# A change to a kernel

A Trainium2 kernel in raw Bass. Each change is traced through the code before it is run; then its result is given, and at the end why.

## The inputs

From the reference program:

~~~python
kernel_name = 'mk_xattn_ffn_d2_seqx_r8_ea6d0d'
~~~

The reference program's inputs, by name, type and shape:

~~~text
x: float32 [128, 64, 128]
ctx_1024: float32 [128, 64, 128]
L0_xattn_wq: float32 [128, 128]
L0_xattn_wk: float32 [128, 128]
L0_xattn_wv: float32 [128, 128]
L0_xattn_wo: float32 [128, 128]
L0_xattn_rel_bias: float32 [32, 16]
L0_ffn_gate_w: float32 [15, 128]
L0_ffn_fc1_w: float32 [15, 256, 128]
L0_ffn_fc1_b: float32 [15, 256]
L0_ffn_geglu_mult: float32 [15, 128]
L0_ffn_fc2_w: float32 [15, 128, 128]
L0_ffn_fc2_b: float32 [15, 128]
L0_ffn_s_fc1_w: float32 [512, 128]
L0_ffn_s_fc1_b: float32 [512]
L0_ffn_s_geglu_mult: float32 [256]
L0_ffn_s_fc2_w: float32 [128, 256]
L0_ffn_s_fc2_b: float32 [128]
L1_xattn_wq: float32 [16, 128, 8]
L1_xattn_bq: float32 [16, 8]
L1_xattn_wk: float32 [16, 128, 8]
L1_xattn_bk: float32 [16, 8]
L1_xattn_wv: float32 [16, 128, 8]
L1_xattn_bv: float32 [16, 8]
L1_xattn_wo: float32 [128, 128]
L1_xattn_bo: float32 [128]
L1_ffn_gate_w: float32 [16, 128]
L1_ffn_w_gate_up: float32 [16, 128, 128]
L1_ffn_w_down: float32 [16, 64, 128]
L1_ffn_shared_w_gate: float32 [352, 128]
L1_ffn_shared_w_up: float32 [352, 128]
L1_ffn_shared_w_down: float32 [128, 352]
L1_ffn_shared_gate_w: float32 [1, 128]
~~~

## The kernel

This version passes the check below. Parts that the changes do not touch are left out, as marked.

~~~python
import math
from contextlib import ExitStack
import numpy as np
import concourse.bass as bass
from concourse import mybir
ALU = mybir.AluOpType
ACT = mybir.ActivationFunctionType
AX = mybir.AxisListType
F32 = mybir.dt.float32
F32R = mybir.dt.float32r
U32 = mybir.dt.uint32
P = 128
B, S, D = 128, 64, 128
H, DH = 16, 8
HQ, HJ = 4, 4
NC = 4
TOK = B * S
TILES = TOK // P
HP = H // 2
AT = 2
AN = AT * P
AG = TILES // AT
FT = 4
# ... lines 24 to 33 left out
NBUCKET = 32
def add(k, n):
    return k + n if n else k
def at_least(engine, sem, value):
    if isinstance(value, int) and value <= 0:
        return
    engine.wait_ge(sem, value)
# ... lines 41 to 48 left out
    def times(self, per, extra=0):
        return add(self.k * (2 * per), per * self.u + extra)
# ... lines 51 to 61 left out
class Memory:
    def __init__(self, nc, ctx):
# ... lines 64 to 68 left out
        self.bias = sb("bias", [P, H * S])
        self.rel = sb("rel", [NBUCKET, H])
        self.buckets = sb("buckets", [NBUCKET, 2 * S - 1])
        self.stage = sb("stage", [P, max(NB) * P])
        self.wq, self.wk, self.wv, self.wo = (sb(n, [P, D]) for n in ("wq", "wk", "wv", "wo"))
        self.bqk = sb("bqk", [P, 2])
        self.bv, self.bo = sb("bv", [P, D]), sb("bo", [P, D])
        self.x = sb("x", [P, 2, AT, D])
        self.ctx = sb("ctx", [P, 2, AT, D])
        self.xn = sb("xn", [P, 2, AT, D])
        self.xres = sb("xres", [P, 2, AT, D])
        self.xnew = sb("xnew", [P, 2, AT, D])
        self.st = sb("st", [P, FT, 6])
        self.mv = sb("mv", [P, FT, 2])
        self.veps = sb("veps", [P, FT])
        self.rstd = sb("rstd", [P, FT])
        self.xcT = sb("xcT", [P, 2 * AN])
        self.qk = sb("qk", [P, 2, 2 * AN], F32R)
        self.kstage = sb("kstage", [P, HJ, AN], F32R)
        self.qst = sb("qst", [P, 2, HJ * AT, 2, P], F32R)
        self.kst = sb("kst", [P, 2, HQ, HJ, AN], F32R)
        self.vst = sb("vst", [P, 2, 2 * AT * HP, 32])
        self.probs = sb("probs", [P, 2, H * S])
        self.rowmax = sb("rowmax", [P, 2, H])
        self.probsT = sb("probsT", [P, 2, 4 * P])
        self.o_sb = sb("o_sb", [P, 2 * AN])
        self.rden = sb("rden", [P, AT * HP, 2])
        self.onorm = sb("onorm", [P, AN])
        self.oT = sb("oT", [P, AN])
        nb = max(NB)
        self.wg = [sb(f"wg{i}", [P, nb, P], F32R) for i in range(2)]
        self.wu = [sb(f"wu{i}", [P, nb, P], F32R) for i in range(2)]
        self.wd = [sb(f"wd{i}", [P, nb, P], F32R) for i in range(2)]
        self.b2 = [sb(f"b2{i}", [ROWS, D], F32R) for i in range(2)]
        self.stack = self.wd[1][:, 0:4 * HJ, :].rearrange("p (i c j) m -> p i c j m", i=2, c=2)
        self.sel = sb("sel", [ROWS, max(NCOMB), P], F32R)
        self.bgu = sb("bgu", [P, 2, nb])
        self.mult = sb("mult", [P, nb])
        self.gateT = sb("gateT", [P, max(LOGITS)])
        def ps(name, banks):
            return ctx.enter_context(nc.psum_tensor(name, [P, banks * 512], F32))
        self.banks = [ps(f"bank{i}", n) for i, n in enumerate((2, 2, 1, 1, 1, 1))]
def constants(nc, mem, dram, sem):
    loaded, bias_summed, bias_ready, zeroed, values_set = (
        sem[n] for n in ("const_loaded", "bias_summed", "bias_ready", "zeroed", "values_set"))
    BIAS_FIRST = 40
    def sync(sp):
        sp.dma_start(mem.rel[:], dram["rel_bias"]).then_inc(loaded, 16)
        sp.dma_start(mem.buckets[:], dram["buckets"]).then_inc(loaded, 16)
        sp.dma_start(mem.ident[:], dram["ident"]).then_inc(loaded, 16)
        sp.dma_start(mem.iota[:], dram["iota"]).then_inc(loaded, 16)
    def tensor(pe, part):
        pe.wait_ge(loaded, 64)
        keys = range(BIAS_FIRST) if part == 0 else range(BIAS_FIRST, S)
        for s in keys:
            for b in range(2):
                last = nc.tensor.matmul(mem.banks[0][b * S:(b + 1) * S, s * H:(s + 1) * H],
                                        mem.buckets[:, S - 1 - s:2 * S - 1 - s], mem.rel[:], start=True, stop=True)
        last.then_inc(bias_summed, 1)
    def scalar(act):
        act.wait_ge(bias_summed, 2)
        nc.scalar.copy(mem.bias[:].rearrange("p (h s) -> p h s", h=H),
                       mem.banks[0][:, :].rearrange("p (s h) -> p h s", h=H)).then_inc(bias_ready, 1)
    def gpsimd(pool):
        nc.gpsimd.memset(mem.minus_half[:], -0.5).then_inc(zeroed, 1)
        nc.gpsimd.memset(mem.kst[:].bitcast(F32), 0.0).then_inc(zeroed, 1)
        nc.gpsimd.memset(mem.qst[:].bitcast(F32), 0.0).then_inc(zeroed, 1)
        pool.wait_ge(zeroed, 1)
    def vector(dve):
        nc.vector.memset(mem.vst[:], 0.0).then_inc(values_set, 1)
        dve.wait_ge(values_set, 1)
        for h2 in range(2):
            nc.vector.memset(mem.vst[h2 * S:(h2 + 1) * S, :, :, 16 + 8 * h2:24 + 8 * h2], 1.0)\
                .then_inc(values_set, 1)
        dve.wait_ge(values_set, 3)
    return dict(sync=sync, tensor=tensor, scalar=scalar, gpsimd=gpsimd, vector=vector)
def attention(nc, sem, once, mem, dram, layer, x_dram, out_dram, x_ready, beside):
    BASE = layer * (AG // 2)
    w_loaded, w_scaled = sem("w_loaded"), sem("w_scaled")
    x_loaded, ctx_loaded, res_loaded, stored = ([sem(f"{n}{u}") for u in range(2)] for n in
                                                ("x_loaded", "ctx_loaded", "res_loaded", "stored"))
    k_spread = [sem(f"k_spread{u}") for u in range(2)]
    stack_ready, stacked, k_staged, q_placed = sem("stack_ready"), sem("stacked"), sem("k_staged"), sem("q_placed")
    stats, ln_scale, ln_chain, xn_ready = sem("stats"), sem("ln_scale"), sem("ln_chain"), sem("xn_ready")
    tr_done, xcT_ready = sem("tr_done"), sem("xcT_ready")
# ... lines 154 to 160 stand in the diff
    scores, pT_ps, o_ps, tp_v, qk_ps, tail = mem.banks
    WEIGHTS = (5, 5 + 8)[layer]
    xt = x_dram.rearrange("(g t p) d -> p g t d", t=AT, p=P)
    ct = dram["ctx"].rearrange("(g t p) d -> p g t d", t=AT, p=P)
    ot = out_dram.rearrange("(g t p) d -> p g t d", t=AT, p=P)
    def group_of(ap, turn):
        g = turn.times(1, -layer * AG)
        if isinstance(g, int):
            return ap[:, g, :, :]
        return ap[:, bass.ds(g, 1), :, :].rearrange("p a t d -> p (a t) d")
    def exists(turn):
        return not isinstance(turn.k, int) or 0 <= turn.times(1, -2 * BASE) < AG
    def run_steps(engine, step, name, part):
        if part == 0:
            step(Turn(BASE, 0) + -3)
            step(Turn(BASE, 0) + -2)
            beside(name, engine, -2)
            return
        for n in range(-1, 2):
            step(Turn(BASE, 0) + n)
            beside(name, engine, n)
        with engine.Fori(BASE + 1, BASE + AG // 2 - 2) as k:
            step(Turn(k, 0))
            step(Turn(k, 1))
        for n in range(AG - 4, AG + 2):
            step(Turn(BASE, 0) + n)
            beside(name, engine, n)
    def opening(turn):
        return layer == 0 and isinstance(turn.k, int) and turn.times(1) == 0
    def sync(sp, part):
        def load_x(h):
            at_least(sp, xn_ready, h.times(1, -1))
            stand_alone(sp, mem)
            sp.dma_start(mem.x[:, h.u], group_of(xt, h)).then_inc(x_loaded[h.u], 16)
        def load_ctx(h):
            at_least(sp, tr_done, h.times(1, -1))
            stand_alone(sp, mem)
            sp.dma_start(mem.ctx[:, h.u], group_of(ct, h)).then_inc(ctx_loaded[h.u], 16)
        def load_res(h):
            at_least(sp, added, h.times(1, -1))
            stand_alone(sp, mem)
            sp.dma_start(mem.xres[:, h.u], group_of(xt, h)).then_inc(res_loaded[h.u], 16)
        def spread_keys(h):
            if opening(h):
                sp.wait_ge(once["zeroed"], 2)
            at_least(sp, k_staged, h.times(2, 2))
            stand_alone(sp, mem)
            at_least(sp, scores_done, h.times(2 * AT, -2 * AT))
            stand_alone(sp, mem)
            for h4 in range(HQ):
                rows = slice(32 * h4, 32 * h4 + 32)
                sp.dma_start(mem.kst[rows, h.u, h4, :, :].bitcast(F32), mem.kstage[rows, :, :].bitcast(F32))\
                    .then_inc(k_spread[h.u], 16)
        def store(h):
            at_least(sp, added, h.times(1, 1))
            stand_alone(sp, mem)
            sp.dma_start(group_of(ot, h), mem.xnew[:, h.u]).then_inc(stored[h.u], 16)
        def load_weights():
            for n, t in (("wq", mem.wq), ("wk", mem.wk), ("wv", mem.wv), ("wo", mem.wo)):
                sp.dma_start(t[:], dram[f"{n}{layer}"]).then_inc(w_loaded, 16)
            if layer:
                sp.dma_start(mem.bqk[:], dram["bqk"]).then_inc(w_loaded, 16)
                sp.dma_start(mem.bv[:], dram["bv"].to_broadcast([P, D])).then_inc(w_loaded, 16)
                sp.dma_start(mem.bo[:], dram["bo"].to_broadcast([P, D])).then_inc(w_loaded, 16)
            sp.dma_start(mem.stage[:, 0:4 * HJ * P], dram["stack"]).then_inc(w_loaded, 16)
        if part == 0 and layer:
            for s, v in x_ready["first"]:
                sp.wait_ge(s, v)
        if part == 1 and layer:
            for s, v in x_ready["all"]:
                sp.wait_ge(s, v)
        if part == 0:
            load_weights()
        def step(g):
            if exists(g + 3):
                load_x(g + 3)
                load_ctx(g + 3)
            if exists(g + 1):
                spread_keys(g + 1)
            if exists(g + -2):
                store(g + -2)
            if exists(g):
                load_res(g)
        run_steps(sp, step, "sync", part)
    def tensor(pe, part):
        def transposes(h):
            at_least(pe, xn_ready, h.times(1, 1))
            at_least(pe, ctx_loaded[h.u], h.loads(1))
            at_least(pe, v_ready, h.times(1))
            for t in range(AT):
                nc.tensor.transpose(tp_v[:, t * P:(t + 1) * P], mem.xn[:, h.u, t, :], mem.ident[:])
            for t in range(AT):
                last = nc.tensor.transpose(tp_v[:, AN + t * P:AN + (t + 1) * P], mem.ctx[:, h.u, t, :], mem.ident[:])
            last.then_inc(tr_done, 1)
        def project_qk(h):
            at_least(pe, xcT_ready, h.times(1, 1))
            at_least(pe, q_placed, h.times(2))
            nc.tensor.matmul(qk_ps[:, 0:AN], mem.wq[:], mem.xcT[:, 0:AN], start=True, stop=True)
            nc.tensor.matmul(qk_ps[:, AN:2 * AN], mem.wk[:], mem.xcT[:, AN:2 * AN], start=True, stop=True)\
                .then_inc(qk_done, 1)
        def stack(h, n):
            if n == 0:
                at_least(pe, qk_hi, h.times(1, 1))
                at_least(pe, qk_lo, h.times(1, 1))
            elif n < 3:
                at_least(pe, k_staged, h.times(2, n))
            else:
                at_least(pe, q_placed, h.times(2, 1))
            i = 1 - n // 2
            for jj in range(2):
                out = qk_ps[:, jj * AN:(jj + 1) * AN]
                for part in range(2):
                    last = nc.tensor.matmul(out, mem.stack[:, i, part, 2 * (n % 2) + jj, :],
                                            mem.qk[:, part, i * AN:(i + 1) * AN], start=(part == 0), stop=(part == 1))
            last.then_inc(stacked, 1)
        def project_v(h):
            at_least(pe, xcT_ready, h.times(1, 1))
            for b in range(2 * AT):
                for h2 in range(2):
                    last = nc.tensor.matmul(tp_v[h2 * S:(h2 + 1) * S, b * 64:(b + 1) * 64],
                                            mem.xcT[:, AN + b * S:AN + (b + 1) * S],
                                            mem.wv[:, h2 * 64:(h2 + 1) * 64], start=True, stop=True)
            last.then_inc(v_done, 1)
        def score(g, t, halves=(0, 1)):
            if opening(g) and t == 0:
                pe.wait_ge(once["bias_ready"], 1)
            at_least(pe, q_placed, g.times(2, 2))
            at_least(pe, k_spread[g.u], g.loads(HQ))
            for half in halves:
                at_least(pe, shifted if layer else scores_read, g.times(2 * AT, 2 * t - 1 + half))
                for j in range(half * HJ // 2, (half + 1) * HJ // 2):
                    for b in range(2):
                        last = nc.tensor.matmul(scores[:, j * 256:(j + 1) * 256], mem.qst[:, g.u, j * AT + t, b, :],
                                                mem.kst[:, g.u, :, j, t * P + b * S:t * P + (b + 1) * S],
                                                start=(b == 0), stop=(b == 1))
                last.then_inc(scores_done, 1)
        def transpose_probs(g, t):
            at_least(pe, exp_done, g.times(AT, t + 1))
            for half in range(2):
                at_least(pe, pT_ready, g.times(2 * AT, 2 * t - 1 + half))
                for i in range(4):
                    hp = 4 * half + i
                    last = nc.tensor.transpose(pT_ps[:, hp * P:(hp + 1) * P],
                                               mem.probs[:, t, hp * P:(hp + 1) * P], mem.ident[:])
                last.then_inc(pT_done, 1)
        def values(g, t):
            at_least(pe, pT_ready, g.times(2 * AT, 2 * t + 2))
            at_least(pe, v_ready, g.times(1, 1))
            if t == 0:
                at_least(pe, o_ready, g.times(1))
            for hp in range(HP):
                col = t * 256 + (hp // 4) * P
                for b in range(2):
                    last = nc.tensor.matmul(o_ps[32 * (hp % 4):32 * (hp % 4) + 32, col + b * S:col + (b + 1) * S],
                                            mem.vst[:, g.u, (2 * t + b) * HP + hp, :],
                                            mem.probsT[:, hp // 4, (hp % 4) * P + b * S:(hp % 4) * P + (b + 1) * S],
                                            start=True, stop=True)
            last.then_inc(pv_done, 1)
        def back_o(g):
            at_least(pe, o_ready, g.times(1, 1))
            at_least(pe, added, g.times(1))
            for i in range(2 * AT):
                last = nc.tensor.transpose(tail[:, i * P:(i + 1) * P], mem.o_sb[:, i * P:(i + 1) * P], mem.ident[:])
            last.then_inc(oT_back, 1)
        def transpose_o(g):
            at_least(pe, normed, g.times(1, 1))
            for t in range(AT):
                last = nc.tensor.transpose(tail[:, t * P:(t + 1) * P], mem.onorm[:, t * P:(t + 1) * P], mem.ident[:])
            last.then_inc(oT_done, 1)
        def project_o(g):
            at_least(pe, oT_ready, g.times(1, 1))
            for t in range(AT):
                last = nc.tensor.matmul(tail[:, AN + t * P:AN + (t + 1) * P], mem.oT[:, t * P:(t + 1) * P],
                                        mem.wo[:], start=True, stop=True)
            last.then_inc(y_done, 1)
        if part:
            pe.wait_ge(w_loaded, 16 * WEIGHTS)
            pe.wait_ge(stack_ready, layer + 1)
            if layer:
                pe.wait_ge(w_scaled, 2)
        def step(g):
            if exists(g + 1):
                project_qk(g + 1)
            if exists(g):
                score(g, 0)
            if exists(g + -2):
                transpose_o(g + -2)
            if exists(g + -1):
                transpose_probs(g + -1, 1)
            if exists(g + -2):
                project_o(g + -2)
            if exists(g + 1):
                stack(g + 1, 0)
                project_v(g + 1)
            if exists(g):
                score(g, 1, [0])
            if exists(g + 1):
                stack(g + 1, 1)
            if exists(g + -1):
                values(g + -1, 1)
            if exists(g + 1):
                stack(g + 1, 2)
            if exists(g):
                score(g, 1, [1])
            if exists(g + 1):
                stack(g + 1, 3)
            if exists(g):
                transpose_probs(g, 0)
            if exists(g + 2):
                transposes(g + 2)
            if exists(g + -1):
                back_o(g + -1)
            if exists(g):
                values(g, 0)
        run_steps(pe, step, "tensor", part)
    def scalar(act, part):
        def copy_xcT(h):
            at_least(act, tr_done, h.times(1, 1))
            at_least(act, v_done, h.times(1))
            nc.scalar.copy(mem.xcT[:], tp_v[:]).then_inc(xcT_ready, 1)
        def split_high(h):
            at_least(act, qk_done, h.times(1, 1))
            at_least(act, stacked, h.times(4))
            if layer:
                nc.scalar.activation(mem.qk[:, 0, 0:AN], qk_ps[:, 0:AN], ACT.Identity, bias=mem.bqk[:, 0:1])
                nc.scalar.activation(mem.qk[:, 0, AN:2 * AN], qk_ps[:, AN:2 * AN], ACT.Identity,
                                     bias=mem.bqk[:, 1:2]).then_inc(qk_hi, 1)
            else:
                nc.scalar.copy(mem.qk[:, 0, :], qk_ps[:]).then_inc(qk_hi, 1)
        def stage_keys(h, n):
            at_least(act, stacked, h.times(4, n + 1))
            p = h + -1
            if n == 0 and not (isinstance(p.k, int) and p.k < 0):
# ... lines 394 to 400 stand in the diff
            for half in range(2):
                at_least(act, pT_done, g.times(2 * AT, 2 * t + half + 1))
                nc.scalar.copy(mem.probsT[:, half, :], pT_ps[:, half * 512:(half + 1) * 512]).then_inc(pT_ready, 1)
        def copy_o(g):
            at_least(act, pv_done, g.times(AT, AT))
            at_least(act, oT_back, g.times(1))
            nc.scalar.copy(mem.o_sb[:], o_ps[:]).then_inc(o_ready, 1)
        def copy_oT(g):
            at_least(act, oT_done, g.times(1, 1))
            at_least(act, y_done, g.times(1))
            nc.scalar.copy(mem.oT[:], tail[:, 0:AN]).then_inc(oT_ready, 1)
        if part:
            act.wait_ge(w_loaded, 16 * WEIGHTS)
            nc.scalar.copy(mem.stack.rearrange("p i c j m -> p (i c j m)"), mem.stage[:, 0:4 * HJ * P])\
                .then_inc(stack_ready, 1)
        def place_queries(h, n):
            if opening(h):
                act.wait_ge(once["zeroed"], 3)
            at_least(act, stacked, h.times(4, 3 + n))
            at_least(act, scores_done, h.times(2 * AT, -2 * AT))
            src = qk_ps[:].rearrange("p (m b s) -> p m b s", b=2, s=S)
            for b in range(2):
                last = nc.scalar.copy(mem.qst[:, h.u, 2 * AT * n:2 * AT * (n + 1), b, b * S:(b + 1) * S],
                                      src[:, :, b, :])
            last.then_inc(q_placed, 1)
        def step(g):
            if exists(g + 1):
                split_high(g + 1)
            if exists(g + -2):
                copy_oT(g + -2)
            if exists(g + -1):
                copy_pT(g + -1, 1)
            if exists(g + 1):
                stage_keys(g + 1, 0)
                stage_keys(g + 1, 1)
            if exists(g) and layer:
                exponentials(g, 0)
            if exists(g + 1):
                place_queries(g + 1, 0)
            if exists(g) and not layer:
                exponentials(g, 0)
            if exists(g + -1):
                copy_o(g + -1)
            if exists(g + 1):
                place_queries(g + 1, 1)
            if exists(g):
                copy_pT(g, 0)
            if exists(g + 2):
                copy_xcT(g + 2)
            if exists(g):
                exponentials(g, 1)
        run_steps(act, step, "scalar", part)
    def vector(dve, part):
        def layer_norm_stats(h):
            at_least(dve, x_loaded[h.u], h.loads(1))
            at_least(dve, xn_ready, h.times(1))
            for t in range(AT):
                last = nc.vector.bn_stats(mem.st[:, t, :], mem.x[:, h.u, t, :])
            last.then_inc(ln_chain, 1)
            dve.wait_ge(ln_chain, h.times(1, 1))
            stand_alone(dve, mem)
            for t in range(AT):
                last = nc.vector.bn_aggr(mem.mv[:, t, :], mem.st[:, t, :])
            last.then_inc(stats, 1)
        def split_low(h):
            at_least(dve, qk_hi, h.times(1, 1))
            hi = mem.qk[:, 0, :].bitcast(F32)
            if layer:
                for i in range(2):
                    part = slice(i * AN, (i + 1) * AN)
                    last = nc.vector.scalar_tensor_tensor(mem.qk[:, 1, part], qk_ps[:, part], mem.bqk[:, i:i + 1],
                                                          hi[:, part], ALU.add, ALU.subtract)
            else:
                last = nc.vector.tensor_tensor(mem.qk[:, 1, :], qk_ps[:], hi, ALU.subtract)
            last.then_inc(qk_lo, 1)
        def halves(tile, half):
            return tile.rearrange("p (k h s) -> p k h s", k=2, s=S)[:, half]
        def add_bias(g, t, half):
            if opening(g):
                dve.wait_ge(once["bias_ready"], 1)
            at_least(dve, scores_done, g.times(2 * AT, 2 * t + half + 1))
            at_least(dve, pT_done, g.times(2 * AT, 2 * t - 2))
            cols = slice(half * 512, (half + 1) * 512)
            nc.vector.tensor_tensor(mem.probs[:, t, cols], scores[:, cols], mem.bias[:, cols], ALU.add)\
                .then_inc(scores_read, 1)
        def row_max(g, t, half):
            n = g.times(2 * AT, 2 * t + half + 1)
            if layer:
                at_least(dve, scores_done, n)
                at_least(dve, pT_done, g.times(2 * AT, 2 * t - 2))
                raw = halves(scores[:, :], half)
            else:
                dve.wait_ge(scores_read, n)
                raw = halves(mem.probs[:, t, :], half)
            nc.vector.tensor_reduce(mem.rowmax[:, t, half * H // 2:(half + 1) * H // 2], raw, AX.X, ALU.max)\
                .then_inc(max_ready, 1)
# ... lines 497 to 504 stand in the diff
            for h2 in range(2):
                part = slice(h2 * S, (h2 + 1) * S)
                src = tp_v[part, 0:AN].rearrange("p (b n d) -> p b n d", b=2 * AT, n=HP)
                to = mem.vst[part, h.u, :, h2 * DH:(h2 + 1) * DH].rearrange("p (b n) d -> p b n d", b=2 * AT)
                if layer:
                    bias = mem.bv[part, h2 * 64:(h2 + 1) * 64].rearrange("p (n d) -> p n d", n=HP)
                    last = nc.vector.tensor_tensor(to, src, bias.unsqueeze(1).to_broadcast([S, 2 * AT, HP, DH]), ALU.add)
                else:
                    last = nc.vector.tensor_copy(to, src)
            last.then_inc(v_ready, 1)
        def divide(g):
            at_least(dve, oT_back, g.times(1, 1))
            back = tail[:, :].rearrange("p (n k h d) -> p n k h d", n=AT * HP, k=2, h=2)
            nc.vector.reciprocal(mem.rden[:], back[:, :, 1, :, 0]).then_inc(rden_ready, 1)
            dve.wait_ge(rden_ready, g.times(1, 1))
            at_least(dve, oT_done, g.times(1))
            nc.vector.tensor_tensor(mem.onorm[:].rearrange("p (n h d) -> p n h d", n=AT * HP, h=2),
                                    back[:, :, 0, :, :], mem.rden[:].unsqueeze(3).to_broadcast([P, AT * HP, 2, DH]),
                                    ALU.mult).then_inc(normed, 1)
        def add_residual(g):
            at_least(dve, y_done, g.times(1, 1))
            if layer:
                at_least(dve, res_biased, g.times(1, 1 - AG))
            else:
                at_least(dve, res_loaded[g.u], g.loads(1))
            p = g + -2
            if not (isinstance(p.k, int) and p.k < 0):
                at_least(dve, stored[p.u], p.loads(1))
            nc.vector.tensor_tensor(mem.xnew[:, g.u].rearrange("p t d -> p (t d)"), tail[:, AN:2 * AN],
                                    mem.xres[:, g.u].rearrange("p t d -> p (t d)"), ALU.add).then_inc(added, 1)
        if layer and part == 0:
            dve.wait_ge(w_loaded, 16 * WEIGHTS)
            nc.vector.tensor_scalar(mem.wq[:], mem.wq[:], float(DH) ** -0.5, None, ALU.mult).then_inc(w_scaled, 1)
            nc.vector.tensor_scalar(mem.bqk[:, 0:1], mem.bqk[:, 0:1], float(DH) ** -0.5, None, ALU.mult)\
                .then_inc(w_scaled, 1)
            dve.wait_ge(w_scaled, 2)
        def soften(g, t):
            for half in range(2):
                if not layer:
                    add_bias(g, t, half)
# ... lines 545 to 551 stand in the diff
                layer_norm_stats(g + 2)
            if exists(g + 1):
                split_low(g + 1)
            if exists(g):
                soften(g, 0)
            if exists(g + 1):
                place_values(g + 1)
            if exists(g + -2):
                add_residual(g + -2)
            if exists(g):
                soften(g, 1)
            if exists(g + -1):
                divide(g + -1)
        run_steps(dve, step, "vector", part)
    def gpsimd(pool, part):
        def ln_scales(h):
            at_least(pool, stats, h.times(1, 1))
            at_least(pool, xn_ready, h.times(1))
            stand_alone(pool, mem)
            nc.gpsimd.tensor_scalar(mem.veps[:, 0:AT], mem.mv[:, 0:AT, 1], EPS, None, ALU.add).then_inc(pool_chain, 1)
            pool.wait_ge(pool_chain, h.times(1, 1))
            nc.gpsimd.tensor_tensor(mem.rstd[:, 0:AT], mem.veps[:, 0:AT], mem.minus_half[:, 0:AT], ALU.pow)\
                .then_inc(ln_scale, 1)
        def normalise(h):
            at_least(pool, ln_scale, h.times(1, 1))
            stand_alone(pool, mem)
            at_least(pool, tr_done, h.times(1, -1))
            stand_alone(pool, mem)
            for t in range(AT):
                last = nc.gpsimd.tensor_scalar(mem.xn[:, h.u, t, :], mem.x[:, h.u, t, :], mem.mv[:, t, 0:1],
                                               mem.rstd[:, t:t + 1], ALU.subtract, ALU.mult)
            last.then_inc(xn_ready, 1)
        def shift(g, t, half):
            at_least(pool, max_ready, g.times(2 * AT, 2 * t + half + 1))
            part = mem.probs[:, t, half * 512:(half + 1) * 512].rearrange("p (h s) -> p h s", s=S)
            top = mem.rowmax[:, t, half * H // 2:(half + 1) * H // 2]
            nc.gpsimd.tensor_tensor(part, part, top.unsqueeze(2).to_broadcast([P, H // 2, S]), ALU.subtract)\
                .then_inc(shifted, 1)
        def bias_residual(g):
            at_least(pool, res_loaded[g.u], g.loads(1))
            nc.gpsimd.tensor_tensor(mem.xres[:, g.u], mem.xres[:, g.u],
                                    mem.bo[:].unsqueeze(1).to_broadcast([P, AT, D]), ALU.add).then_inc(res_biased, 1)
        pool_chain = gp_chain
        if layer and part == 0:
            pool.wait_ge(w_loaded, 16 * WEIGHTS)
        def step(g):
            if exists(g + 2):
                ln_scales(g + 2)
                normalise(g + 2)
# ... lines 601 to 609 stand in the diff
            "first": [(stored[u], 16 * (BASE + 2)) for u in range(2)],
            "normalised": (xn_ready, 2 * BASE + AG)}
    return dict(sync=sync, tensor=tensor, scalar=scalar, vector=vector, gpsimd=gpsimd), done
def feed_forward(nc, ctx, mem, dram, layer, x_dram, out_dram, x_ready, beside):
    L = f"f{layer}_"
    def sem(name):
        return ctx.enter_context(nc.semaphore(L + name))
    def sb(name, shape, dt=F32):
        return mem_ff(name, shape, dt)
    def mem_ff(name, shape, dt):
        if name not in mem.ff:
            mem.ff[name] = mem.ctx_stack.enter_context(nc.sbuf_tensor("ff_" + name, shape, dt))
        return mem.ff[name]
    nb, ncomb, topk, nlog, nexp = NB[layer], NCOMB[layer], TOPK[layer], LOGITS[layer], EXPERTS[layer]
    act_fn = ACT.Silu if layer else ACT.Gelu
    biased = layer == 0
    w_staged, w_hi, w_lo, w_misc, w_mult, stage_scaled = (sem(n) for n in ("w_staged", "w_hi", "w_lo", "w_misc", "w_mult", "stage_scaled"))
    x_loaded, res_loaded, stored = ([sem(f"{n}{u}") for u in range(2)] for n in ("x_loaded", "res_loaded", "stored"))
    stats, ln_scale, ln_chain, pool_chain, xn_ready = (sem(n) for n in ("stats", "ln_scale", "ln_chain", "pool_chain", "xn_ready"))
    xT_done, xT_ready, x_hi, x_lo = (sem(n) for n in ("xT_done", "xT_ready", "x_hi", "x_lo"))
    logits_done, route, route_exp, route_gate = (sem(n) for n in ("logits_done", "route", "route_exp", "route_gate"))
    comb_ready, combT_done, combT_ready = (sem(n) for n in ("comb_ready", "combT_done", "combT_ready"))
    gate_done, up_done, comb_done, act_done = (sem(n) for n in ("gate_done", "up_done", "comb_done", "act_done"))
    hidden, hidden_scaled, h_hi, h_lo, down_done = (sem(n) for n in ("hidden", "hidden_scaled", "h_hi", "h_lo", "down_done"))
    y_ready, y_back, added = (sem(n) for n in ("y_ready", "y_back", "added"))
    x = sb("x", [P, 2, FT, D])
    xres = sb("xres", [P, 2, FT, D])
    xnew = sb("xnew", [P, 2, FT, D])
    xn = sb("xn", [P, FT, D])
    def xT_of(h):
        return mem.xcT if isinstance(h.k, int) and h.times(1) == 0 else mem.o_sb
    def router_bank(h):
        return y1 if isinstance(h.k, int) and h.times(1) == 0 else tail
    xTh = sb("xTh", [P, 2, FN], F32R)
    xTl = sb("xTl", [P, 2, FN], F32R)
    combT = sb("combT", [ROWS, 2, FN], F32R)
    activated = mem.probs[:, 0, :].rearrange("p (n t) -> p n t", n=2)
    hid = mem.probs[:, 1, :].rearrange("p (n t) -> p n t", n=2)
    product, yT = (mem.probsT[:, 0, :], mem.xcT[:]), mem.probsT[:, 1, :]
    hh_hl = [sb("hh", [P, 2, FN], F32R), sb("hl", [P, 2, FN], F32R)]
    hh, hl = ([hh_hl[i][:, 0], hh_hl[i][:, 1], mem.kstage[:, 2 * i:2 * i + 2, :].rearrange("p j t -> p (j t)")]
              for i in range(2))
    z17 = sb("z", [P, FT, 32])
    zmax = sb("zmax", [P, FT])
    pexp = sb("pexp", [P, FT, NE])
    psum = sb("psum_z", [P, FT])
    top = sb("top", [P, FT, 8])
    idx = sb("idx", [P, FT, 8], U32)
    idxf = sb("idxf", [P, FT, 8])
    wsum = sb("wsum", [P, FT])
    onehot = sb("onehot", [P, FT, 4, NE])
    comb = sb("comb", [P, FT, 32])
    comb_h = sb("comb_h", [P, FT, 32], F32R)
    comb2 = sb("comb2", [P, FT, ROWS])
    gu01, gu23, misc0, y0, y1, tail = mem.banks
    gate_ps = [gu01[:, 0:512], gu01[:, 512:1024]]
    up_ps = [gu23[:, 0:512], gu23[:, 512:1024]]
    comb_ps = misc0
    y_ps = [y0, y1]
    xt = x_dram.rearrange("(g t p) d -> p g t d", t=FT, p=P)
    ot = out_dram.rearrange("(g t p) d -> p g t d", t=FT, p=P)
    def group_of(ap, turn):
        g = turn.times(1)
        if isinstance(g, int):
            return ap[:, g, :, :]
        return ap[:, bass.ds(g, 1), :, :].rearrange("p a t d -> p (a t) d")
    def has_comb(b):
        return b < ncomb
    def two_ahead(g):
        return not (isinstance(g.k, int) and 2 * g.k + g.u + 2 >= FG)
    def slots(engine, per_slot):
        def step(g, first, last):
            for b in range(nb):
                per_slot(g, b, first, last)
        run_groups(engine, FG, step)
    def before(g, b, n):
        return (g, b - n) if b >= n else (g + -1, b - n + nb)
    def count(g, b, extra=0):
        return g.times(nb, b + extra)
    LAG = 3
# ... lines 690 to 695 left out
    ROUTE = ["largest", "shift", "sum_and_top", "inverse_and_places", "scale", "sum_of_top", "guard", "inverse_of_top",
# ... lines 697 to 701 left out
    SHIFTED = ROUTE.index("shift") + 1
    def sync(sp, at=None):
# ... lines 704 to 731 left out
        if at is not None:
            if at == AG - 4:
# ... lines 734 to 737 left out
            if AG - 4 <= at < AG:
                load_weights(at - (AG - 4))
# ... lines 740 to 752 left out
    def tensor(pe, at=None):
# ... lines 754 to 816 left out
        if at is not None:
            if at == AG - 1:
                transpose_x(z)
            if at == AG:
# ... lines 821 to 853 left out
    def scalar(act, at=None):
# ... lines 855 to 905 left out
        if at is not None:
            if AG - 3 <= at <= AG:
                high_weights(at - (AG - 3))
            if at == AG - 1:
                copy_xT(z)
                high_x(z)
            if at == AG:
# ... lines 913 to 938 left out
    def vector(dve, at=None):
# ... lines 940 to 952 left out
        def normalise(h):
            at_least(dve, ln_scale, h.times(1, 1))
            at_least(dve, xT_done, h.times(1))
            for t in range(FT):
                last = nc.vector.tensor_scalar(xn[:, t, :], x[:, h.u, t, :], mem.mv[:, t, 0:1],
                                               mem.rstd[:, t:t + 1], ALU.subtract, ALU.mult)
            last.then_inc(xn_ready, 1)
        def route_step(h, n):
            name = ROUTE[n]
            def rows(column, width):
                return column.to_broadcast([P, FT, width])
            if name == "largest":
                at_least(dve, logits_done, h.times(1, 1))
            if name == "shift":
# ... lines 967 to 975 left out
            raw = router_bank(h)[:, 0:FT * 32].rearrange("p (t e) -> p t e", t=FT)
            if name == "largest":
                last = nc.vector.tensor_reduce(zmax[:], raw[:, :, 0:nexp], AX.X, ALU.max)
            elif name == "shift":
                if layer:
                    nc.vector.tensor_copy(z17[:, :, NE:NE + 1], raw[:, :, NE:NE + 1])
                last = nc.vector.tensor_tensor(z17[:, :, 0:nexp], raw[:, :, 0:nexp], rows(zmax[:].unsqueeze(2), nexp),
                                               ALU.subtract)
            elif name == "sum_and_top":
                for t in range(FT):
                    nc.vector.max(top[:, t, :], pexp[:, t, :])
                last = nc.vector.tensor_reduce(psum[:], pexp[:, :, 0:nexp], AX.X, ALU.add)
            elif name == "inverse_and_places":
                for t in range(FT):
                    nc.vector.max_index(idx[:, t, :], top[:, t, :], pexp[:, t, :])
                last = nc.vector.reciprocal(psum[:], psum[:])
            elif name == "scale":
                nc.vector.tensor_copy(idxf[:], idx[:])
                last = nc.vector.tensor_tensor(top[:, :, 0:topk], top[:, :, 0:topk], rows(psum[:].unsqueeze(2), topk), ALU.mult)
            elif name == "sum_of_top":
                for k in range(topk):
                    nc.vector.tensor_tensor(onehot[:, :, k, :], mem.iota[:].unsqueeze(1).to_broadcast([P, FT, NE]),
                                            rows(idxf[:, :, k:k + 1], NE), ALU.is_equal)
                last = nc.vector.tensor_reduce(wsum[:], top[:, :, 0:topk], AX.X, ALU.add)
# ... lines 1000 to 1003 left out
            elif name == "weights":
                last = nc.vector.tensor_tensor(top[:, :, 0:topk], top[:, :, 0:topk], rows(wsum[:].unsqueeze(2), topk), ALU.mult)
            elif name == "put_weights":
                for k in range(topk):
                    last = nc.vector.tensor_tensor(onehot[:, :, k, :], onehot[:, :, k, :], rows(top[:, :, k:k + 1], NE),
# ... lines 1009 to 1017 left out
            elif name == "parts":
                nc.vector.tensor_copy(comb2[:, :, 0:32], comb_h[:].bitcast(F32))
                nc.vector.tensor_tensor(comb2[:, :, 32:64], comb[:], comb_h[:].bitcast(F32), ALU.subtract)\
# ... lines 1021 to 1064 left out
        def low_weights(i):
            dve.wait_ge(w_staged, 16 * (i + 1 + (i == 3 and biased)))
            if i == 2 and biased:
                dve.wait_ge(w_misc, 16 * 3)
                staged = mem.stage[:, 0:nb * P].rearrange("p (b f) -> p b f", b=nb)
                nc.vector.tensor_tensor(staged, staged, mem.mult[:].unsqueeze(2).to_broadcast([P, nb, P]), ALU.mult)\
                    .then_inc(stage_scaled, 1)
            dve.wait_ge(w_hi, i + 1)
            if i < 3:
                w = (mem.wg, mem.wu, mem.wd)[i]
                nc.vector.tensor_tensor(w[1][:, 0:nb, :].rearrange("p b f -> p (b f)"), mem.stage[:, 0:nb * P],
                                        w[0].bitcast(F32)[:, 0:nb, :].rearrange("p b f -> p (b f)"), ALU.subtract)\
                    .then_inc(w_lo, 1)
            elif biased:
                nc.vector.tensor_tensor(mem.b2[1][:], mem.stage[0:ROWS, 0:D], mem.b2[0].bitcast(F32)[:], ALU.subtract)\
# ... lines 1080 to 1082 left out
        if at is not None:
            if AG - 3 <= at <= AG:
                low_weights(at - (AG - 3))
            if at == AG - 3:
                layer_norm_stats(z)
                constant_columns()
            if at == AG - 2:
                normalise(z)
                layer_norm_stats(z + 1)
            if at == AG:
                for n in range(len(ROUTE)):
                    route_step(z, n)
            if at == AG + 1:
# ... lines 1096 to 1112 left out
    def gpsimd(pool, at=None):
# ... lines 1114 to 1120 left out
        def low_x(h):
            at_least(pool, x_hi, h.times(1, 1))
            nc.gpsimd.tensor_tensor(xTl[:, h.u], xT_of(h)[:], xTh.bitcast(F32)[:, h.u], ALU.subtract).then_inc(x_lo, 1)
        def low(g, b):
# ... lines 1125 to 1127 left out
            nc.gpsimd.tensor_tensor(hl[b % LAG], hid[:, n], hh[b % LAG].bitcast(F32), ALU.subtract).then_inc(h_lo, 1)
        if at is not None:
            if at == AG - 3:
                ln_scales(z)
            if at == AG - 2:
                ln_scales(z + 1)
            if at == AG - 1:
# ... lines 1135 to 1148 left out
def decoder_kernel(nc, dram, out):
    with ExitStack() as ctx:
        mem = Memory(nc, ctx)
        mem.ff, mem.ctx_stack = {}, ctx
        mem.tick = ctx.enter_context(nc.semaphore("tick"))
# ... lines 1154 to 1162 left out
        def beside_first(name, engine, n):
# ... lines 1164 to 1167 left out
            if n >= AG - 4:
                f0[name](engine, n)
        def beside_second(name, engine, n):
            if n >= AG - 4:
# ... lines 1172 to 1206 left out
def bucket_table():
    rel = S - 1 - np.arange(2 * S - 1)
    half, exact, far = NBUCKET // 2, NBUCKET // 4, 128
    dist = np.abs(rel)
    log = np.log((np.maximum(dist, 1) / exact).astype(np.float32)) / np.float32(math.log(far / exact))
    large = np.minimum(exact + (log * (half - exact)).astype(np.int32), half - 1)
    bucket = (rel > 0) * half + np.where(dist < exact, dist, large)
# ... lines 1214 to 1231 left out
def layout(inp):
# ... lines 1233 to 1236 left out
    def heads_last(w):
        return w.transpose(1, 0, 2).reshape(D, H * DH)
# ... lines 1239 to 1278 left out
def kernel(**inputs):
# ... lines 1280 to 1291 left out
    return result.results[0]["out"].reshape(B, S, D)
~~~

## The check

Each version is built for the chip and then run in the instruction-level simulator with its race detector on. The run must end, and the outputs must be finite and agree with the reference within bounds. A version can fail by a data race, a semaphore race, a deadlock, NaN or inf, wrong values, a read of memory that it has not written, or a refusal by the build. The simulator fills memory that was never written with NaN and refuses most reads of bytes that still belong to an earlier tile.

## Change 1, to the kernel above

~~~diff
--- before.py
+++ after.py
@@ -154,7 +154,7 @@
     qk_done, qk_hi, qk_lo = sem("qk_done"), sem("qk_hi"), sem("qk_lo")
     v_done, v_ready = sem("v_done"), sem("v_ready")
     scores_done, scores_read, max_ready, shifted = sem("scores_done"), sem("scores_read"), sem("max_ready"), sem("shifted")
-    exp_done = sem("exp_done")
+    exp_done, shifted_beside = sem("exp_done"), sem("shifted_beside")
     pT_done, pT_ready, pv_done, o_ready = sem("pT_done"), sem("pT_ready"), sem("pv_done"), sem("o_ready")
     oT_back, rden_ready, normed, oT_done, oT_ready = sem("o_back"), sem("rden"), sem("normed"), sem("oT_done"), sem("oT_ready")
     y_done, res_biased, added = sem("y_done"), sem("res_biased"), sem("added")
@@ -394,7 +394,12 @@
                 at_least(act, k_spread[p.u], p.loads(HQ))
             nc.scalar.copy(mem.kstage[:, 2 * n:2 * n + 2, :].rearrange("p j t -> p (j t)"), qk_ps[:]).then_inc(k_staged, 1)
         def exponentials(g, t):
-            at_least(act, shifted, g.times(2 * AT, 2 * t + 2))
+            if layer:
+                at_least(act, shifted, g.times(2 * AT, 2 * t + 2))
+            else:
+                at_least(act, shifted, g.times(2 * AT - 1, 2 * t + 1))
+                if t == 0:
+                    at_least(act, shifted_beside, g.times(1, 1))
             nc.scalar.activation(mem.probs[:, t, :], mem.probs[:, t, :], ACT.Exp).then_inc(exp_done, 1)
         def copy_pT(g, t):
             at_least(act, pv_done, g.times(AT, t))
@@ -497,8 +502,9 @@
         def shift(g, t, half):
             dve.wait_ge(max_ready, g.times(2 * AT, 2 * t + half + 1))
             top = mem.rowmax[:, t, half * H // 2:(half + 1) * H // 2]
-            nc.vector.tensor_tensor(halves(mem.probs[:, t, :], half), halves(scores[:, :], half),
-                                    top.unsqueeze(2).to_broadcast([P, H // 2, S]), ALU.subtract).then_inc(shifted, 1)
+            nc.vector.tensor_tensor(halves(mem.probs[:, t, :], half), halves((scores if layer else mem.probs[:, t, :])[:, :], half),
+                                    top.unsqueeze(2).to_broadcast([P, H // 2, S]), ALU.subtract)\
+                .then_inc(shifted if layer else shifted_beside, 1)
         def place_values(h):
             at_least(dve, v_done, h.times(1, 1))
             at_least(dve, pv_done, h.times(AT, -AT))
@@ -545,7 +551,7 @@
             for half in range(2):
                 row_max(g, t, half)
             for half in range(2):
-                if layer:
+                if layer or (t, half) == (0, 1):
                     shift(g, t, half)
         def step(g):
             if exists(g + 2):
@@ -601,9 +607,9 @@
             if exists(g + -1) and layer:
                 bias_residual(g + -1)
             if exists(g) and not layer:
-                for t in range(AT):
-                    shift(g, t, 0)
-                    shift(g, t, 1)
+                shift(g, 0, 0)
+                shift(g, 1, 0)
+                shift(g, 1, 1)
         run_steps(pool, step, "gpsimd", part)
     gp_chain = sem("pool_chain")
     done = {"all": [(stored[u], 16 * (BASE + AG // 2)) for u in range(2)],
~~~

### Trace

1. The diff, hunk by hunk.
 - Hunk 154: adds one semaphore, `shifted_beside`.
 - Hunk 394: `exponentials` for layer 0 waits `shifted` at `g.times(2 * AT - 1, 2 * t + 1)`, and for t = 0 also `shifted_beside` at `g.times(1, 1)`. Layer 1 keeps `g.times(2 * AT, 2 * t + 2)`. Buffer: `mem.probs[:, t, :]`.
 - Hunk 497: the vector `shift` reads `scores` in layer 1 and `mem.probs[:, t, :]` in layer 0, and increments `shifted` or `shifted_beside` respectively.
 - Hunk 545: `soften` now also calls `shift(g, 0, 1)` in layer 0.
 - Hunk 601: the gpsimd step drops `shift(g, 0, 1)` and keeps (0,0), (1,0) and (1,1).

2. Operand legality of the new vector instruction. `halves` turns `[P, 1024]` into (k=2, h=8, s=64) and picks one half, so the output is `[128, 8, 64]`. `top` is `rowmax[:, 0, 8:16]` broadcast to the same shape. Both inputs are F32 in SBUF starting at partition 0, so the different-quadrant hang of two SBUF inputs does not arise. `mem.probs[:, t, :][:, :]` is a plain 2-D view, already used by `row_max`. Nothing illegal appears.

3. Does the vector engine read its own results too early? The Trainium skill's VectorE page says the DRAIN does not protect a same-engine read-after-write and that a semaphore does. For g = 0 the order on the queue is `add_bias(0,0,0)`, `add_bias(0,0,1)`, `row_max` twice, `shift(0,0,1)`. `row_max` for half 1 has `dve.wait_ge(scores_read, n)` with n = 2, covering the probs bytes. The shift has `dve.wait_ge(max_ready, ...)` with value 0 + 0 + 1 + 1 = 2, covering both maxima. A middle trip at g = 10 gives 42, reached by the forty-second `row_max`. The reads are ordered.

4. Does `exponentials` in layer 0 count correctly? Pool increments `shifted` three times a group. For g = 0, t = 0 the wait is 1, which is (0,0). For t = 1 it is 3, which is (1,1). At g = 10 the values are 31 and 33; at g = 31 they are 94 and 96. `shifted_beside` rises once per group and is awaited at g + 1: 1, 11, 32. Both halves of probs row 0 and both of row 1 are therefore covered. Each semaphore has a single incrementing engine during layer 0, so no other increment meets these waits.

5. Can `rowmax` or `probs` be overwritten while a shift still uses them? `add_bias(g+1, t, half)` waits `pT_done` at `(g+1).times(4, 2t - 2)`. For g + 1 = 1, t = 0 this is 2, so both half transposes of (0, 0) are done. Those wait `exp_done` at 1, which itself follows `shifted` >= 1 and `shifted_beside` >= 1. `row_max(1, 0, ·)` follows `add_bias` through `scores_read`. For t = 1 the value is 4, behind `exp_done` 2 and `shifted` 3. The reuse is closed through the exponential.

6. Pool and vector now shift different halves of row 0 at once: columns 0:512 against 512:1024, rowmax 0:8 against 8:16. The bytes are disjoint. The shared SBUF port may delay one engine, which alters time only.

7. Where else is `shifted` awaited? Two printed places: `exponentials`, and in `score` the line `at_least(pe, shifted if layer else scores_read, g.times(2 * AT, 2 * t - 1 + half))`. In layer 0 the latter uses `scores_read`, still four per group. In layer 1 both use `shifted` with four per group, counted from `BASE`.

8. Do the two layers share these semaphores? `sem` is an argument of `attention` and its body is left out. The printed waits settle the question, however. `WEIGHTS = (5, 5 + 8)[layer]` is cumulative on `w_loaded`, whose increments are 5 in layer 0 and 8 in layer 1. `stack_ready` is awaited at `layer + 1` with one increment per call. `BASE = layer * (AG // 2)` starts layer 1 at turn number 32, and `res_biased`, incremented only in layer 1, needs the correction `1 - AG`. So the counts carry over: one `shifted` for both layers.

9. Numbers: TILES = 128 * 64 / 128 = 64 and AG = 32. Before the change, layer 0 left `shifted` at 32 * 4 = 128. After it, layer 0 leaves 32 * 3 = 96, with 32 more in `shifted_beside`, which layer 1 never awaits.

10. First group of layer 1, k = 16, u = 0. PE reaches `score(g, 0)` with half 0: the wait is 16 * 8 + 0 - 1 = 127. `shifted` stands at 96. Can something raise it? In layer 1 only the vector `shift` increments it, since the pool branch is under `not layer`. That shift waits `max_ready` at 128 + 1 = 129. The matching `row_max` waits `scores_done` at 129, whose 129th increment is the matmul that PE is holding back. Layer 0 provided only 128 of those. PE, vector and then scalar stand in a cycle.

11. Could the cycle be broken by an omitted compensation? The diff contains no added increment of `shifted` and no offset in the layer 1 waits, and the earlier arithmetic of 128 against 127 was met precisely because of the fourth increment per group. Other counters are intact: `max_ready` still gains 128 in layer 0, as do `scores_done` and `scores_read`; `exp_done` gains 64.

12. Ranking. Layer 0 traces clean: the new read, write and waits are ordered, and its values are unchanged. The stall at the first `score` of layer 1 depends on no schedule: 127 is needed, 96 is available, and every further increment lies behind that wait. A hang is forecast, with PE stuck on `shifted` and the others behind it.

Verdict before the run: it deadlocks (chance of passing: 3 in 100).

### Result

The version deadlocked.

~~~text
DeadlockException: Deadlock detected!
simulate(): machine quiescent with 21 timeline(s) still parked — deadlock:
  Core 0: PE waits for DVE, DVE waits for PE.
  The program has branches, so an instruction said to be still to come may never run.
  Core 0: PE is stuck at I-3945 (Matmult, kernel.py:293): attn_shifted (Sem136) is 96 and must be >= 127. DVE I-10441 (TensorTensor, kernel.py:505) would add 1, but comes 4 instructions after I-10435, where DVE is stuck; 31 more instructions would add to it.
  Core 0: DVE is stuck at I-10435 (EventSemaphore, just be
~~~

## Trying a fix

Trace steps 9 and 10 found this fault: `attn_shifted` is 96 and PE needs 127, with DVE parked behind it. The message breaks off inside DVE's line. Layer 1 needs `- AG` in both its `shifted` waits, in `score` and in `exponentials`, as `res_biased` has.

~~~diff
--- before.py
+++ after.py
@@ -288,5 +288,5 @@
             at_least(pe, k_spread[g.u], g.loads(HQ))
             for half in halves:
-                at_least(pe, shifted if layer else scores_read, g.times(2 * AT, 2 * t - 1 + half))
+                at_least(pe, shifted if layer else scores_read, g.times(2 * AT, 2 * t - 1 + half - layer * AG))
                 for j in range(half * HJ // 2, (half + 1) * HJ // 2):
                     for b in range(2):
@@ -396,5 +396,5 @@
         def exponentials(g, t):
             if layer:
-                at_least(act, shifted, g.times(2 * AT, 2 * t + 2))
+                at_least(act, shifted, g.times(2 * AT, 2 * t + 2 - AG))
             else:
                 at_least(act, shifted, g.times(2 * AT - 1, 2 * t + 1))
~~~

The first layer 1 `score` now waits for 95 and 96, which the pool has supplied; `exponentials` waits for 98 and 100, reached by four vector shifts, and the last wait is 224 = 96 + 128. Layer 0 keeps its waits. The switch from pool to vector increments at 96 stands where it stood at 128, after the counted ones. The remaining risk is a race that the deadlock hid, or a left-out wait; both look small. Chance of passing: 90 in 100.

The patched version passed the check.

The pass confirms the count: both offset waits fall due in order through layer 1, and no race that the deadlock hid appeared. The patch cures the fault and gives up nothing of the change: the vector engine still shifts the second half of row 0 in layer 0. The two offsets were run together, so neither is proven alone; the patched version was not run on a chip.

## Why change 1 failed

The rule is the code's semaphore arithmetic: `shifted` is one semaphore for both layers, so a layer 1 wait is right only if layer 0 leaves behind what the wait's formula assumes. Before the change the four layer 0 shifts of a group all raised it, which matched `2 * AT`. A chip would hang too, since the `score` wait can never be met there either.

The trace in hindsight. One detail is false: step 10 ends by putting scalar into the cycle with PE and vector. The message's cycle holds PE and DVE alone; scalar can only wait behind it, as step 12 says. Steps 8, 9 and 10 decided the case. Step 8 met the left-out definition of `sem` by inference from `WEIGHTS`, `stack_ready`, `BASE` and the `1 - AG` correction of `res_biased`; the message's count in layer 1 settles that the semaphore is shared. The layer 0 counts of step 4 (1 and 3, 31 and 33, 94 and 96) recount correctly, and the patched version passed with those waits left as they were. No second fault showed.

To carry over. When a change alters how often one layer raises a semaphore that is counted across layers, as when some increments move to another semaphore, total what that layer now leaves behind and recompute every later layer's wait on it, in each engine that waits.
